# A change to a kernel

A Trainium2 kernel in raw Bass. Each change is traced through the code before it is run; then its result is given, and at the end why.

## The inputs

From the reference program:

~~~python
kernel_name = 'mk_decoder_preln_d2_seqx_r8_2e7b72'
~~~

The reference program's inputs, by name, type and shape:

~~~text
x: float32 [128, 64, 128]
ctx_1024: float32 [128, 64, 128]
mask_BxSxS2_ff0: float32 [128, 64, 64]
L0_attn_Wq: float32 [128, 1024]
L0_attn_Wkv: float32 [128, 128]
L0_attn_Wout: float32 [1024, 128]
L0_attn_bout: float32 [128]
L0_attn_rel_emb: float32 [32, 16]
L0_xattn_Wq: float32 [128, 128]
L0_xattn_bq: float32 [128]
L0_xattn_Wk: float32 [128, 128]
L0_xattn_bk: float32 [128]
L0_xattn_Wv: float32 [128, 128]
L0_xattn_bv: float32 [128]
L0_xattn_Wo: float32 [128, 128]
L0_xattn_bo: float32 [128]
L0_ffn_clip_x: float32 [1]
L0_ffn_clip_down: float32 [1]
L0_ffn_w_gate: float32 [352, 128]
L0_ffn_w_up: float32 [352, 128]
L0_ffn_w_down: float32 [128, 352]
L1_attn_norm1_w: float32 [128]
L1_attn_norm2_w: float32 [128]
L1_attn_g_wq: float32 [128, 128]
L1_attn_g_kv_down: float32 [128, 32]
L1_attn_g_k_up: float32 [32, 32]
L1_attn_g_v_up: float32 [32, 32]
L1_attn_g_wo: float32 [128, 128]
L1_attn_l_wq: float32 [128, 128]
L1_attn_l_wk: float32 [128, 32]
L1_attn_l_wv: float32 [128, 32]
L1_attn_l_wo: float32 [128, 128]
L1_xattn_Wq: float32 [128, 1024]
L1_xattn_bq: float32 [1024]
L1_xattn_Wk: float32 [128, 1024]
L1_xattn_bk: float32 [1024]
L1_xattn_Wv: float32 [128, 1024]
L1_xattn_bv: float32 [1024]
L1_xattn_Wo: float32 [1024, 128]
L1_xattn_bo: float32 [128]
L1_ffn_weight: float32 [128, 128]
L1_ffn_aux_weight1: float32 [128, 128]
L1_ffn_aux_weight2: float32 [128, 128]
L1_ffn_bias: float32 [128]
~~~

## The kernel

This version passes the check below. Parts that the changes do not touch are left out, as marked.

~~~python
from contextlib import ExitStack
import numpy as np
import concourse.bass as bass
from concourse import mybir
F32 = mybir.dt.float32
BF16 = mybir.dt.bfloat16
ALU = mybir.AluOpType
ACT = mybir.ActivationFunctionType
AX = mybir.AxisListType
P = 128
D = 128
S = 64
HEADS = 16
DH = 64
HD = 8
KVG = 4
# ... lines 17 to 19 left out
GROUP = 4
# ... lines 21 to 26 left out
CONSTS = {}
def constants():
    cols, at = [], 0
    def put(name, a):
# ... lines 31 to 37 left out
    tok = np.arange(P) % S
    j = np.arange(S)
    put("causal_add", np.where(j[None, :] > tok[:, None], np.float32(NEG), np.float32(0)))
    n = np.maximum(np.arange(2 * S - 1) - (S - 1), 0)
    nf = np.maximum(n, 1).astype(np.float32)
    large = 16 + (np.log(nf / np.float32(16)) / np.float32(np.log(128 / 16)) * 16).astype(np.int32)
    bucket = np.where(n < 16, n, np.minimum(large, 31))
    put("toeplitz", (np.arange(32)[:, None] == bucket[None, :]).astype(np.float32))
# ... lines 46 to 52 stand in the diff
        freq = tok.astype(np.float32)[:, None] * inv[None, :]
        cos = np.repeat(np.cos(freq).astype(np.float32), 2, axis=1)
        sin = np.repeat(np.sin(freq).astype(np.float32), 2, axis=1)
        sin[:, 0::2] *= -1
        put(name, np.concatenate([cos, sin], axis=1))
    return np.concatenate(cols, axis=1)
constants()
CW = sum(w for _, _, w in CONSTS.values())
def after(eng, sem, t, back=0, per=1):
    if isinstance(t, int) and t - back < 0:
        return
    eng.wait_ge(sem, (t - back + 1) * per)
def gate(k, eng):
    eng.sem_inc(k["gates"], 1)
# ... lines 67 to 70 left out
def skewed(eng, n, pieces, unroll=2):
# ... lines 72 to 86 left out
def tile_of(tensor, t):
    return tensor[:, t * D:(t + 1) * D] if isinstance(t, int) else tensor[:, bass.ds(t * D, D)]
def bcast(ap, pos, n):
    v = ap.unsqueeze(pos)
    shape = list(v.shape)
    shape[pos] = n
    return v.to_broadcast(shape)
def const(k, name):
    at, rows, width = CONSTS[name]
    return k["constant"][0:rows, at:at + width]
def allocator(nc, ctx, prefix):
    def sb(name, shape, dt=F32):
        return ctx.enter_context(nc.sbuf_tensor(f"{prefix}_{name}", shape, dt))
    def ps(name, dt=F32):
        return ctx.enter_context(nc.psum_tensor(f"{prefix}_{name}", [P, 2048 // (4 if dt == F32 else 2)], dt))
    def sem(name):
        handle = ctx.enter_context(nc.semaphore(f"{prefix}_{name}"))
        USED.add(handle.num)
        return handle
    return sb, ps, sem
# ... lines 107 to 119 left out
    sb, _, _ = allocator(k["nc"], res, "late")
# ... lines 121 to 126 left out
def load_late_weights(k, sp, loaded):
    dr = k["dram"]
# ... lines 129 to 132 left out
    for to, frm in parts:
        sp.dma_start(to, frm, allow_slow_non_contiguous=True).then_inc(loaded, 16)
    sp.wait_ge(loaded, 16 * len(parts))
def setup(k, res, first):
    nc, dr = k["nc"], k["dram"]
    sb, _, _ = allocator(nc, res, "w")
    k["constant"] = sb("constant", [P, CW])
    k["X"] = sb("x", [P, k["NT"] * D])
    k["H"] = sb("h", [P, k["NT"] * D])
    k["ones"] = sb("ones", [P, P])
# ... lines 143 to 154 stand in the diff
    k["f_wd"] = sb("f_wd", [P, 3, D], BF16)
    k["f_sg"] = sb("f_sg", [P, 3])
    k["f_su"] = sb("f_su", [P, 3])
    k["f_sd"] = sb("f_sd", [P, D])
    k["f_clip"] = sb("f_clip", [P, 2])
    k["s_w"] = [sb(f"s_w{n}", [P, D + 64]) for n in range(2)]
    k["s_wo"] = [sb(f"s_wo{n}", [P, D]) for n in range(2)]
# ... lines 162 to 171 left out
    with ExitStack() as ctx:
        sb, ps, sem = allocator(nc, ctx, "prep")
# ... lines 174 to 185 left out
        rows = sb("rows", [1, 3, D])
# ... lines 187 to 192 left out
        pa, pb, pc, pd, pe_, pf, pg, ph = [ps(f"p{n}") for n in range(8)]
        x_loaded, first_loaded = sem("x_loaded"), sem("constants_and_buckets_loaded")
        loaded, cleared, tposed, tcopied = sem("loaded"), sem("cleared"), sem("transposed"), sem("transposes_copied")
        chain, lat, rowsum, biasp, m1, m1c, m2 = (sem("quant_chain"), sem("latent_product"), sem("row_sums"),
                                                  sem("bias_product"), sem("product1"), sem("product1_copied"), sem("product2"))
        bcol, fT, fTc, fd, done = sem("bv_spread"), sem("fw_transposed"), sem("fw_copied"), sem("diag_ready"), sem("done")
        ident = const(k, "ident")
        loads = []
        def load(dst, src):
            loads.append((dst, src))
# ... lines 203 to 208 left out
        load(k["a_wo"][:, :, :], dr["L0_attn_Wout"].rearrange("(c p) n -> p c n", p=P))
        load(xwo[:, :, :], dr["L1_xattn_Wo"].rearrange("(c p) n -> p c n", p=P))
        load(k["l_bias"][:, :], dr["L1_ffn_bias"].rearrange("(p a) -> p a", a=1))
        for n, name in enumerate(("L0_attn_bout", "L0_xattn_bo", "L1_xattn_bo")):
            load(rows[0:1, n, :], dr[name].rearrange("(a n) -> a n", a=1))
        for name, dst in (("L0_xattn_Wq", "cwq"), ("L0_xattn_Wk", "cwk"), ("L0_xattn_Wv", "cwv"),
                          ("L0_xattn_Wo", "cwo"), ("L1_ffn_weight", "lw"),
# ... lines 216 to 223 stand in the diff
        for n, name in enumerate(("L0_ffn_w_gate", "L0_ffn_w_up")):
            for c, (f0, fn) in enumerate(FCH):
                load(fw[0:fn, 3 * n + c, 0:D], dr[name][f0:f0 + fn, :])
        load(fw[:, 6, :], dr["L0_ffn_w_down"])
        for n, name in enumerate(("L1_attn_norm1_w", "L1_attn_norm2_w")):
            load(nw[:, n:n + 1], dr[name].rearrange("(p a) -> p a", a=1))
        load(raw_s[0][:, 0:D], dr["L1_attn_g_wq"])
# ... lines 231 to 242 left out
        with nc.Block() as block:
            @block.sync
            def _(sp):
                sp.dma_start(*loads[0]).then_inc(first_loaded, 16)
                for to, frm in loads[2::2]:
                    sp.dma_start(to, frm, allow_slow_non_contiguous=True).then_inc(loaded, 16)
                for c0 in range(0, k["NT"], 8):
                    n = min(8, k["NT"] - c0)
                    sp.dma_start(k["X"][:, c0 * D:(c0 + n) * D].rearrange("p (t d) -> p t d", d=D),
                                 dr["x"].rearrange("(t p) d -> p t d", p=P)[:, c0:c0 + n, :]).then_inc(x_loaded, 16)
                sp.wait_ge(loaded, 16 * (len(loads) - 2))
                sp.wait_ge(x_loaded, 16 * -(-k["NT"] // 8))
# ... lines 255 to 260 left out
            def _(pool):
                pool.memset(k["ones"][:, :], 1.0).then_inc(cleared, 1)
# ... lines 263 to 270 left out
            def _(pe):
# ... lines 272 to 284 left out
                pe.transpose(pb[0:32, D:2 * D], kvd[:, :], ident).then_inc(tposed, 1)
                pe.wait_ge(tcopied, 6)
                pe.matmul(pb[:, 256:320], kvdT[:, :], kvup[:, :], start=True, stop=True).then_inc(lat, 1)
                pe.matmul(pb[:, 384:512], sq["la1"][:, :], sq["lwT"][:, :], start=True, stop=True).then_inc(m1, 1)
# ... lines 289 to 297 left out
                pe.matmul(pa[:, 0:D], sq["lm"][:, :], sq["la2"][:, :], start=True, stop=True).then_inc(m2, 1)
# ... lines 299 to 305 left out
                pe.matmul(ph[:, 3 * D:4 * D], k["ones"][:, :], fdiag[:, :], start=True, stop=True).then_inc(fT, 1)
            @block.vector
            def _(dve):
                dve.wait_ge(first_loaded, 32)
                dve.wait_ge(biasp, 1)
                causal = const(k, "causal_add")
                for e in range(2):
                    for n, bank in enumerate((pc, pd)):
                        src = bank[:, :].rearrange("p (j h e) -> p h j e", h=8, e=2)[:, :, :, e]
                        dve.scalar_tensor_tensor(out=k["a_bias"][:, e, :, n * 32:n * 32 + 32], in0=src, scalar=float(DH) ** 0.5,
                                                 in1=bcast(causal[:, n * 32:n * 32 + 32], 1, 8),
                                                 op0=ALU.mult, op1=ALU.add)
# ... lines 318 to 326 stand in the diff
                dve.tensor_copy(kvdT[:, :], pb[0:32, D:2 * D]).then_inc(tcopied, 1)
                dve.tensor_scalar(cbvB[:, :], k["ones"][:, :], cbv[:, 0:1], None, ALU.mult).then_inc(bcol, 1)
                dve.tensor_tensor(xbvB[:, :, :], bcast(k["ones"][:, :], 1, 8), bcast(xbv[:, :], 2, P), ALU.mult).then_inc(bcol, 1)
                dve.wait_ge(m1, 1)
                dve.tensor_copy(sq["lm"][:, :], pb[:, 384:512]).then_inc(m1c, 1)
                c = [0]
                def link(ins):
# ... lines 334 to 353 left out
                dve.tensor_scalar(fdiag[:, :], ident, fscale[:, 6:7], None, ALU.mult).then_inc(fd, 1)
# ... lines 355 to 361 left out
                dve.wait_ge(m2, 1)
# ... lines 363 to 369 left out
def new_norm(nc, ctx, prefix):
    sb, ps, sem = allocator(nc, ctx, prefix + "n")
    return {"stats": sb("stats", [P, 2, 6]), "mv": sb("mv", [P, 2, 2]), "ve": sb("ve", [P, 2]), "rstd": sb("rstd", [P, 2]),
            "xn": sb("xn", [P, 2, D]), "xT": sb("xT", [P, 2, P]),
            "stats_done": sem("stats"), "mv_done": sem("mean_var"), "ve_done": sem("var_eps"), "rstd_done": sem("rstd"),
            "xn_done": sem("normed"), "xT_psum": sem("xT_psum"), "xT_done": sem("xT")}
def norm_measure(k, norm, dve, src, t, s):
    dve.bn_stats(norm["stats"][:, s, :], src).then_inc(norm["stats_done"], 1)
    after(dve, norm["stats_done"], t)
    after(dve, norm["rstd_done"], t, 2)
    gate(k, dve)
    dve.bn_aggr(norm["mv"][:, s, :], norm["stats"][:, s, :]).then_inc(norm["mv_done"], 1)
def norm_rsqrt(k, norm, pool, t, s):
    after(pool, norm["mv_done"], t)
    pool.tensor_tensor(norm["ve"][:, s:s + 1], norm["mv"][:, s, 1:2], k["eps_ln"][:, :], ALU.add).then_inc(norm["ve_done"], 1)
    after(pool, norm["ve_done"], t)
    after(pool, norm["xn_done"], t, 2)
    pool.tensor_tensor(norm["rstd"][:, s:s + 1], norm["ve"][:, s:s + 1], k["neg_half"][:, 0:1], ALU.pow).then_inc(norm["rstd_done"], 1)
def norm_apply(norm, dve, src, t, s):
    after(dve, norm["rstd_done"], t)
    after(dve, norm["xT_psum"], t, 2)
    dve.tensor_scalar(norm["xn"][:, s, :], src, norm["mv"][:, s, 0:1], norm["rstd"][:, s:s + 1],
                      ALU.subtract, ALU.mult).then_inc(norm["xn_done"], 1)
def wide_self_attention(k):
    nc, NT, X = k["nc"], k["NT"], k["X"]
    ident = const(k, "ident")
    scale = float(DH) ** -0.5
    with ExitStack() as ctx:
        sb, ps, sem = allocator(nc, ctx, "sa")
        norm = new_norm(nc, ctx, "sa")
        qT = sb("qT", [P, 2, 8, P])
        kT = sb("kT", [P, 2, P])
        vx = sb("vx", [P, 4, 2, DH])
        sc = sb("sc", [P, 2, 2, 8, S])
        mx = sb("mx", [P, 2, 16])
        sm = sb("sm", [P, 2, 16])
        rs = sb("rs", [P, 2, 16])
        pt = sb("pt", [P, 2, 2, 4, 2, S])
        oT = sb("oT", [P, 2, 2, 4, P])
        xb = sb("xb", [P, 2, D])
        misc = ps("misc")
# ... lines 411 to 413 left out
        yy = ps("yy")
        q_psum, q_done, kv_psum, k_done, v_done = sem("q_psum"), sem("q"), sem("kv_psum"), sem("k"), sem("v")
        s_psum, biased, max_done, shifted = sem("scores_psum"), sem("scores"), sem("row_max"), sem("shifted")
        exp_done, sum_done, inv_done, prob_done = sem("exp"), sem("row_sum"), sem("inverse"), sem("probs")
        p_psum, p_done, o_psum, o_done = sem("probsT_psum"), sem("probsT"), sem("outT_psum"), sem("outT")
        y_psum, xb_done, x_done = sem("y_psum"), sem("x_plus_bias"), sem("x")
        with nc.Block() as block:
            @block.tensor
            def _(pe):
                def turn(t, four):
# ... lines 424 to 428 left out
                def key_value(t, four):
                    s = four % 2
                    xT = norm["xT"]
# ... lines 432 to 447 left out
                def scores(t, four):
# ... lines 449 to 458 left out
                def turn_probs(t, four):
# ... lines 460 to 490 left out
                def turned(t, four):
                    s = four % 2
                    after(act, norm["xT_psum"], t)
                    after(act, q_psum, t, 2, per=2)
                    act.activation(norm["xT"][:, s, :], misc[:, 0:P], ACT.Copy).then_inc(norm["xT_done"], 1)
# ... lines 496 to 508 left out
                def exponent(t, four):
                    s = four % 2
                    after(act, shifted, t)
                    act.activation(sc[:, s, :, :, :], sc[:, s, :, :, :], ACT.Exp).then_inc(exp_done, 1)
# ... lines 513 to 527 left out
                def measure(t, four):
                    norm_measure(k, norm, dve, tile_of(X, t), t, four % 2)
                def apply(t, four):
                    norm_apply(norm, dve, tile_of(X, t), t, four % 2)
# ... lines 532 to 550 left out
                def residual(t, four):
                    s = four % 2
                    after(dve, y_psum, t)
                    after(dve, xb_done, t)
                    dve.tensor_tensor(tile_of(X, t), yy[:, 0:D], xb[:, s, :], ALU.add).then_inc(x_done, 1)
                def copy_x(t, four):
                    s = four % 2
                    after(dve, x_done, t, 2)
                    dve.tensor_tensor(xb[:, s, :], tile_of(X, t), k["a_row"][:, :], ALU.add).then_inc(xb_done, 1)
# ... lines 560 to 562 left out
                def rsqrt(t, four):
                    norm_rsqrt(k, norm, pool, t, four % 2)
                def normalise(t, four):
                    s = four % 2
                    after(pool, inv_done, t)
                    v = sc[:, s, :, :, :].rearrange("p e c j -> p (e c) j")
                    pool.tensor_tensor(v, v, bcast(rs[:, s, :], 2, S), ALU.mult).then_inc(prob_done, 1)
                skewed(pool, NT, [(0, rsqrt), (2, normalise)], 4)
def wide_cross_attention(k):
    nc, NT, X = k["nc"], k["NT"], k["X"]
    ident = const(k, "ident")
    scale = float(DH) ** -0.5
    with ExitStack() as ctx:
        sb, ps, sem = allocator(nc, ctx, "xa")
        norm = new_norm(nc, ctx, "xa")
        cx = sb("cx", [P, 2, D])
        cT = sb("cT", [P, 2, P])
        qT = sb("qT", [P, 2, 8, P])
        kT = sb("kT", [P, 2, 8, P])
        vx = sb("vx", [P, 4, 2, 4, 2, DH])
        sc = sb("sc", [P, 2, 2, 8, S])
        mx = sb("mx", [P, 2, 16])
        sm = sb("sm", [P, 2, 16])
        rs = sb("rs", [P, 2, 16])
        pt = sb("pt", [P, 2, 2, 4, 2, S])
        oT = sb("oT", [P, 2, 2, 4, P])
        xb = sb("xb", [P, 2, D])
        misc = ps("misc")
# ... lines 591 to 593 left out
        yy = ps("yy")
        ctx_in = [sem(f"ctx_in{s}") for s in range(2)]
        cT_psum, cT_done = sem("cT_psum"), sem("cT")
        q_psum, q_done, k_psum, k_done, v_psum, v_done = sem("q_psum"), sem("q"), sem("k_psum"), sem("k"), sem("v_psum"), sem("v")
        s_psum, max_done, shifted = sem("scores_psum"), sem("row_max"), sem("shifted")
        exp_done, sum_done, inv_done, prob_done = sem("exp"), sem("row_sum"), sem("inverse"), sem("probs")
        p_psum, p_done, o_psum, o_done = sem("probsT_psum"), sem("probsT"), sem("outT_psum"), sem("outT")
        y_psum, xb_done, x_done = sem("y_psum"), sem("x_plus_bias"), sem("x")
        with nc.Block() as block:
            @block.sync
            def _(sp):
                def load(t, s):
                    after(sp, cT_psum, t, 2)
                    src = k["dram"]["ctx_1024"]
                    src = src[t * P:(t + 1) * P, :] if isinstance(t, int) else src[bass.ds(t * P, P), :]
                    sp.dma_start(cx[:, s, :], src).then_inc(ctx_in[s], 16)
                skewed(sp, NT, [(0, load)])
            @block.tensor
            def _(pe):
# ... lines 613 to 650 left out
                def scores(t, four):
# ... lines 652 to 661 left out
                def turn_probs(t, four):
# ... lines 663 to 670 left out
                def attend(t, four):
# ... lines 672 to 683 left out
                def output(t, four):
# ... lines 685 to 692 left out
            def _(act):
                def turned(t, four):
# ... lines 695 to 699 left out
                def values(t, four):
                    after(act, o_psum, t, 4)
                    for order in range(2):
                        act.wait_ge(v_psum, t * 2 + order + 1)
                        act.activation(vx[:, four, order, :, :, :].rearrange("p m e d -> p (m e d)"), oo[order][:, :], ACT.Copy).then_inc(v_done, 1)
                def exponent(t, four):
                    s = four % 2
                    after(act, shifted, t, per=2)
                    act.activation(sc[:, s, :, :, :], sc[:, s, :, :, :], ACT.Exp, scale=scale).then_inc(exp_done, 1)
                def probsT(t, four):
# ... lines 710 to 714 left out
                def outT(t, four):
# ... lines 716 to 722 left out
            def _(dve):
                def measure(t, four):
                    norm_measure(k, norm, dve, tile_of(X, t), t, four % 2)
                def apply(t, four):
                    norm_apply(norm, dve, tile_of(X, t), t, four % 2)
# ... lines 728 to 741 left out
                def softmax(t, four):
                    s = four % 2
                    after(dve, s_psum, t)
                    for e in range(2):
                        dve.tensor_reduce(mx[:, s, 8 * e:8 * e + 8], qs[e][:, :].rearrange("p (c j) -> p c j", j=S),
                                          AX.X, ALU.max).then_inc(max_done, 1)
                    after(dve, p_psum, t, 2, per=2)
                    for e in range(2):
                        dve.wait_ge(max_done, t * 2 + e + 1)
                        dve.tensor_tensor(sc[:, s, e, :, :], qs[e][:, :].rearrange("p (c j) -> p c j", j=S),
                                          bcast(mx[:, s, 8 * e:8 * e + 8], 2, S), ALU.subtract).then_inc(shifted, 1)
                def sums(t, four):
                    s = four % 2
                    after(dve, exp_done, t)
                    dve.tensor_reduce(sm[:, s, :], sc[:, s, :, :, :].rearrange("p e c j -> p (e c) j"), AX.X, ALU.add).then_inc(sum_done, 1)
                    after(dve, sum_done, t)
                    after(dve, prob_done, t, 2)
                    dve.reciprocal(rs[:, s, :], sm[:, s, :]).then_inc(inv_done, 1)
                def residual(t, four):
                    s = four % 2
                    after(dve, y_psum, t)
                    after(dve, xb_done, t)
                    dve.tensor_tensor(tile_of(X, t), yy[:, 0:D], xb[:, s, :], ALU.add).then_inc(x_done, 1)
                def copy_x(t, four):
                    s = four % 2
                    after(dve, x_done, t, 2)
                    dve.tensor_tensor(xb[:, s, :], tile_of(X, t), k["x_row"][:, :], ALU.add).then_inc(xb_done, 1)
                skewed(dve, NT, [(4, residual), (2, softmax), (0, measure), (3, copy_x), (2, sums), (1, queries), (0, apply), (1, keys)], 4)
            @block.gpsimd
            def _(pool):
                def rsqrt(t, four):
                    norm_rsqrt(k, norm, pool, t, four % 2)
                def normalise(t, four):
                    s = four % 2
                    after(pool, inv_done, t)
                    v = sc[:, s, :, :, :].rearrange("p e c j -> p (e c) j")
                    pool.tensor_tensor(v, v, bcast(rs[:, s, :], 2, S), ALU.mult).then_inc(prob_done, 1)
                skewed(pool, NT, [(0, rsqrt), (2, normalise)], 4)
# ... lines 780 to 984 stand in the diff
    NG = NT // GROUP
    GW = GROUP * P
    with ExitStack() as ctx:
        sb, ps, sem = allocator(nc, ctx, "ff")
        HT = sb("hidden", [P, 3, NT * P])
        identb = sb("identb", [P, P], BF16)
        amax = sb("amax", [P, 3])
# ... lines 992 to 1003 left out
        def scale_steps(dve, n, top_ready):
            dve.wait_ge(top_ready, 1)
            dve.tensor_scalar(sig[:, n:n + 1], sig[:, n:n + 1], 1.0, None, ALU.add).then_inc(scales[n], 1)
            dve.wait_ge(scales[n], 1)
            dve.reciprocal(sig[:, n:n + 1], sig[:, n:n + 1]).then_inc(scales[n], 1)
            dve.wait_ge(scales[n], 2)
            dve.scalar_tensor_tensor(out=sact[:, n:n + 1], in0=sig[:, n:n + 1], scalar=1.0 / QMAX, in1=alltop[:, n:n + 1],
                                     op0=ALU.mult, op1=ALU.mult).then_inc(scales[n], 1)
            dve.wait_ge(scales[n], 3)
            dve.reciprocal(sinv[:, n:n + 1], sact[:, n:n + 1]).then_inc(scales[n], 1)
        e_done, top_done, all_done, cleared = sem("exp_clip"), sem("top"), sem("all_top"), sem("cleared")
        with nc.Block() as block:
            @block.scalar
            def _(act):
                act.activation(sig[:, :], k["f_clip"][:, :], ACT.Exp, scale=-1.0).then_inc(e_done, 1)
                act.activation(identb[:, :], ident, ACT.Copy)
            @block.vector
            def _(dve):
# ... lines 1022 to 1030 left out
                def apply(g, s):
# ... lines 1032 to 1046 left out
            def _(pool):
                def rsqrt(g, s):
# ... lines 1049 to 1056 left out
        with ExitStack() as c2:
# ... lines 1058 to 1065 left out
            r1, r2, q_done, t_psum, t_done = sem2("clip_high"), sem2("rounded"), sem2("quantised"), sem2("xT_psum"), sem2("xT")
# ... lines 1067 to 1070 left out
            with nc.Block() as block:
# ... lines 1072 to 1106 left out
                def _(pe):
                    def turn(g, s):
# ... lines 1109 to 1122 left out
                def _(act):
                    def turned(g, s):
                        after(act, t_psum, g)
                        after(act, u_psum, g, 2, per=3)
                        act.activation(xqT[:, s, :], tp[s][:, 0:GW], ACT.Copy).then_inc(t_done, 1)
# ... lines 1128 to 1181 left out
    nc, NT, X, H = k["nc"], k["NT"], k["X"], k["H"]
    ident = const(k, "ident")
    groups = const(k, "group_of_row")
    mask = const(k, "mask_local" if local else "mask_global")
    rope = const(k, "rope_local" if local else "rope_global")
    w, wo = k["s_w"][local], k["s_wo"][local]
    VW = HD + 1
    NQK = HEADS + KVG
    with ExitStack() as ctx:
        sb, ps, sem = allocator(nc, ctx, "lo" if local else "gl")
# ... lines 1192 to 1202 left out
        qT = sb("qT", [P, 2, 2, 4, S])
        kz = sb("kz", [P, 2, 2, KVG, S])
        vz = sb("vz", [P, 4, 2, 2, 2, VW])
        pr = sb("pr", [P, 2, 8, 2, S])
        rs = sb("rs", [P, 2, HEADS])
        o = sb("o", [P, 2, HEADS, HD])
        oT = sb("oT", [P, 2, P])
        hsum = sb("hsum", [P, 2, D])
        misc, qkv, tq, tk, av, yy = ps("misc"), ps("qkv"), ps("tq"), ps("tk"), ps("av"), ps("yy")
        ss = [ps("ss0"), ps("ss1")]
# ... lines 1213 to 1225 left out
                def turn(t, four):
                    s = four % 2
                    after(pe, sg["normed"], t)
                    after(pe, sg["hT"], t, 1)
                    pe.transpose(misc[:, 0:P], hn[:, s, :], ident).then_inc(sg["hT_psum"], 1)
# ... lines 1231 to 1266 left out
                def turn_out(t, four):
                    s = four % 2
                    after(pe, sg["out"], t)
                    after(pe, sg["hsum"], t, 1)
                    pe.transpose(yy[:, 0:P], o[:, s, :, :].rearrange("p h d -> p (h d)"), ident).then_inc(sg["outT_psum"], 1)
                def output(t, four):
                    s = four % 2
                    after(pe, sg["outT"], t)
                    pe.matmul(yy[:, P:2 * P], oT[:, s, :], wo[:, :], start=True, stop=True).then_inc(sg["y_psum"], 1)
# ... lines 1276 to 1280 left out
                def turned(t, four):
                    s = four % 2
                    after(act, sg["hT_psum"], t)
                    after(act, sg["qkv_psum"], t, 2)
                    act.activation(hT[:, s, :], misc[:, 0:P], ACT.Copy).then_inc(sg["hT"], 1)
# ... lines 1286 to 1314 left out
                def outT(t, four):
                    s = four % 2
                    after(act, sg["outT_psum"], t)
                    act.activation(oT[:, s, :], yy[:, 0:P], ACT.Copy).then_inc(sg["outT"], 1)
# ... lines 1319 to 1446 left out
                def rsqrt(t, four):
                    s = four % 2
                    after(pool, sg["var_eps"], t)
                    after(pool, sg["hidden"], t, 2)
                    pool.tensor_tensor(rstd[:, s:s + 1], ve[:, s:s + 1], k["neg_half"][:, 0:1], ALU.pow).then_inc(sg["rstd"], 1)
# ... lines 1452 to 1464 left out
def last_layer(k):
    nc, NT, X = k["nc"], k["NT"], k["X"]
    NG, GW = NT // GROUP, GROUP * P
    ident = const(k, "ident")
    with ExitStack() as ctx:
        sb, ps, sem = allocator(nc, ctx, "la")
        stats, mv = sb("stats", [P, 2, GROUP, 6]), sb("mv", [P, 2, GROUP, 2])
        ve, rstd = sb("ve", [P, 2, GROUP]), sb("rstd", [P, 2, GROUP])
        xn = sb("xn", [P, 2, GROUP, D])
        xT = sb("xT", [P, 2, GW])
# ... lines 1475 to 1480 left out
        xT_psum, xT_done, y_psum, tanh_done, back_psum = sem("xT_psum"), sem("xT"), sem("y_psum"), sem("tanh"), sem("back_psum")
# ... lines 1482 to 1504 left out
                def turned(g, s):
                    after(act, xT_psum, g)
                    after(act, y_psum, g, 2)
                    act.activation(xT[:, s, :], turned_ps[s][:, :], ACT.Copy).then_inc(xT_done, 1)
# ... lines 1509 to 1530 left out
                def residual(g, s):
                    after(dve, back_psum, g)
                    landed(dve, stored, g, s, 2)
                    x = X[:, g * GW:(g + 1) * GW] if isinstance(g, int) else X[:, bass.ds(g * GW, GW)]
                    dve.tensor_tensor(out[:, s, :], back_ps[s][:, :], x, ALU.add).then_inc(out_done, 1)
# ... lines 1536 to 1571 left out
def kernel(**inputs):
# ... lines 1573 to 1576 left out
    for name, a in list(inputs.items()) + [("constants", constants())]:
# ... lines 1578 to 1581 left out
        dram["mask" if name.startswith("mask") else name] = nc.dram_tensor(
# ... lines 1583 to 1585 left out
    dram["out"] = nc.dram_tensor("out_dram", (tokens, D), F32, kind="ExternalOutput").ap()
# ... lines 1587 to 1589 left out
~~~

## The check

Each version is built for the chip and then run in the instruction-level simulator with its race detector on. The run must end, and the outputs must be finite and agree with the reference within bounds. A version can fail by a data race, a semaphore race, a deadlock, NaN or inf, wrong values, a read of memory that it has not written, or a refusal by the build. The simulator fills memory that was never written with NaN and refuses most reads of bytes that still belong to an earlier tile.

## Change 1, to the kernel above

~~~diff
--- before.py
+++ after.py
@@ -46,7 +46,7 @@
     dist = np.arange(-S, S)[:, None] - j[None, :]
     for name, drop in (("mask_global", dist < 0), ("mask_local", (dist < 0) | (dist >= WINDOW))):
         put(name, np.where(drop & (np.arange(P)[:, None] >= S), np.float32(DROPPED), np.float32(0)))
-    put("head_of_row", ((np.arange(P) // HD % 8)[:, None] == np.arange(8)[None, :]).astype(np.float32))
+    put("head_of_quarter", ((np.arange(P) // HD % 4)[:, None] == np.arange(4)[None, :]).astype(np.float32))
     put("group_of_row", ((np.arange(32) // HD)[:, None] == np.arange(4)[None, :]).astype(np.float32))
     for name, base in (("rope_global", 1000000.0), ("rope_local", 10000.0)):
         inv = (np.float32(1.0) / np.float32(base) ** (np.arange(0, HD, 2, dtype=np.float32) / np.float32(HD))).astype(np.float32)
@@ -143,12 +143,12 @@
     k["neg_half"] = sb("neg_half", [P, 32])
     k["eps_ln"], k["eps_rms"], k["eps_qk"] = sb("eps_ln", [P, 1]), sb("eps_rms", [P, 1]), sb("eps_qk", [P, 32])
     k["gates"] = res.enter_context(nc.semaphore("gates"))
-    k["c_wq"] = sb("c_wq", [P, 2, 2, 64])
-    k["c_wk"] = sb("c_wk", [P, 2, 2, 64])
+    k["c_wq"] = sb("c_wq", [P, D])
+    k["c_wk"] = sb("c_wk", [P, D])
     k["c_wv"] = sb("c_wv", [P, D])
     k["c_wo"] = sb("c_wo", [P, D])
-    k["c_bq"] = sb("c_bq", [P, 2])
-    k["c_bk"] = sb("c_bk", [P, 2])
+    k["c_bq"] = sb("c_bq", [P, 1])
+    k["c_bk"] = sb("c_bk", [P, 1])
     k["c_row"] = sb("c_row", [P, D])
     k["f_wg"] = sb("f_wg", [P, FF], BF16)
     k["f_wu"] = sb("f_wu", [P, FF], BF16)
@@ -216,8 +216,7 @@
                           ("L1_ffn_aux_weight1", "la1"), ("L1_ffn_aux_weight2", "la2")):
             load(sq[dst][:, :], dr[name])
         for name, dst in (("L0_xattn_bq", k["c_bq"]), ("L0_xattn_bk", k["c_bk"])):
-            for c in range(2):
-                load(dst[c * 64:c * 64 + 64, :], dr[name].rearrange("(g r) -> r g", g=2))
+            load(dst[:, :], dr[name].rearrange("(p a) -> p a", a=1))
         load(cbv[:, :], dr["L0_xattn_bv"].rearrange("(p a) -> p a", a=1))
         for n, name in enumerate(("L0_ffn_clip_x", "L0_ffn_clip_down")):
             load(k["f_clip"][:, n:n + 1], dr[name].rearrange("(a n) -> a n", a=1).to_broadcast([P, 1]))
@@ -318,9 +317,9 @@
                 dve.wait_ge(loaded, 16 * (len(loads) - 2))
                 dve.wait_ge(cleared, 8)
                 dve.wait_ge(tposed, 1)
-                for dup in range(2):
-                    dve.tensor_copy(k["c_wq"][:, :, dup, :], pa[:, 0:D].rearrange("p (g r) -> p g r", g=2))
-                    dve.tensor_copy(k["c_wk"][:, :, dup, :], pa[:, D:2 * D].rearrange("p (g r) -> p g r", g=2))
+                dve.tensor_copy(k["c_wq"][:, :], pa[:, 0:D])
+                dve.tensor_copy(k["c_wk"][:, :], pa[:, D:2 * D])
+                dve.tensor_scalar(k["c_bq"][:, :], k["c_bq"][:, :], float(HD) ** -0.5, None, ALU.mult)
                 dve.tensor_copy(k["c_wv"][:, :], pa[:, 2 * D:3 * D]).then_inc(tcopied, 3)
                 dve.tensor_copy(k["c_wo"][:, :], pa[:, 3 * D:4 * D]).then_inc(tcopied, 1)
                 dve.tensor_copy(sq["lwT"][:, :], pb[:, 0:D]).then_inc(tcopied, 1)
@@ -780,205 +779,205 @@
 def narrow_cross_attention(k):
     nc, NT, X = k["nc"], k["NT"], k["X"]
     ident = const(k, "ident")
-    heads = const(k, "head_of_row")
+    quarter = const(k, "head_of_quarter")
     scale = float(HD) ** -0.5
-    VW = HD + 1
     with ExitStack() as ctx:
         sb, ps, sem = allocator(nc, ctx, "ca")
         norm = new_norm(nc, ctx, "ca")
         cx = sb("cx", [P, 2, D])
-        cT = sb("cT", [P, 2, P])
+        xcT = sb("xcT", [P, 2, 2 * P])
         mask = sb("mask", [P, 2, S])
-        qz = sb("qz", [P, 2, 2, P])
-        kt = sb("kt", [P, 2, 2, S])
-        kz = sb("kz", [P, 2, 2, 8, S])
-        vz = sb("vz", [P, 2, 8, 2, 2, VW])
-        sc = sb("sc", [P, 2, HEADS, S])
+        qT = sb("qT", [P, 2, P])
+        kT = sb("kT", [P, 2, P])
+        kz = sb("kz", [P, 2, 4, P])
+        vz = sb("vz", [P, 4, 2, 8, 32])
+        vo = sb("vo", [P, 2, 32])
+        sc = sb("sc", [P, 4, HEADS, S])
         mx = sb("mx", [P, 2, HEADS])
-        rs = sb("rs", [P, 2, HEADS])
         pt = sb("pt", [P, 2, 8, P])
-        o = sb("o", [P, 2, HEADS, HD])
+        rden = sb("rden", [P, 2, P])
         oT = sb("oT", [P, 2, P])
-        xb = sb("xb", [P, 2, D])
-        misc, misc2 = ps("misc"), ps("misc2")
-        ss = [ps("ss0"), ps("ss1")]
+        m1, m2 = ps("m1"), ps("m2")
         pp = [ps("pp0"), ps("pp1")]
-        av, yy = ps("av"), ps("yy")
+        ss = ctx.enter_context(nc.psum_tensor("ca_ss", [P, 4, 512], F32))
+        num, den = ss[:, 0, 256:384], ss[:, 0, 384:512]
         ctx_in = [sem(f"ctx_in{s}") for s in range(2)]
         mask_in = [sem(f"mask_in{s}") for s in range(2)]
         zeroed, one = sem("zeroed"), sem("ones")
-        cT_psum, cT_done, q_psum, q_done, k_done, kz_done = (sem("cT_psum"), sem("cT"), sem("qk_psum"), sem("q"),
-                                                             sem("k"), sem("k_blocks"))
-        v_psum, v_done, s_psum, biased, max_done, shifted = (sem("v_psum"), sem("v"), sem("scores_psum"), sem("scores"),
-                                                             sem("row_max"), sem("shifted"))
+        xT_psum, xT_done, qkv_psum, q_done, k_done, kz_done = (sem("xcT_psum"), sem("xcT"), sem("qkv_psum"), sem("q"),
+                                                               sem("k"), sem("k_blocks"))
+        v_done, s_psum, biased, max_done, shifted = (sem("v"), sem("scores_psum"), sem("scores"), sem("row_max"), sem("shifted"))
         exp_done, p_psum, p_done, a_psum, inv_done, o_done = (sem("exp"), sem("probsT_psum"), sem("probsT"),
-                                                              sem("av_psum"), sem("inverse"), sem("out"))
-        oT_psum, oT_done, y_psum, xb_done, x_done = (sem("outT_psum"), sem("outT"), sem("y_psum"),
-                                                     sem("x_plus_bias"), sem("x"))
+                                                              sem("outT_psum"), sem("inverse"), sem("outT"))
+        y_psum, x_done = sem("y_psum"), sem("x")
         with nc.Block() as block:
             @block.sync
             def _(sp):
                 def load(t, s):
                     at = slice(t * P, (t + 1) * P) if isinstance(t, int) else bass.ds(t * P, P)
-                    after(sp, cT_psum, t, 2)
+                    after(sp, xT_psum, t, 2)
                     sp.dma_start(cx[:, s, :], k["dram"]["ctx_1024"][at, :]).then_inc(ctx_in[s], 16)
                     after(sp, biased, t, 2, per=2)
                     sp.dma_start(mask[:, s, :], k["dram"]["mask"][at, :]).then_inc(mask_in[s], 16)
                 skewed(sp, NT, [(0, load)])
             @block.tensor
             def _(pe):
-                def turn(t, s):
+                def turn(t, four):
+                    s = four % 2
                     after(pe, norm["xn_done"], t)
                     landed(pe, ctx_in, t, s)
-                    after(pe, cT_done, t, 1)
-                    after(pe, v_done, t, 2, per=4)
-                    pe.transpose(misc[:, 0:P], norm["xn"][:, s, :], ident).then_inc(norm["xT_psum"], 1)
-                    pe.transpose(misc[:, P:2 * P], cx[:, s, :], ident).then_inc(cT_psum, 1)
-                def project(t, s):
-                    after(pe, norm["xT_done"], t)
-                    after(pe, cT_done, t)
-                    after(pe, q_done, t, 1, per=4)
-                    after(pe, k_done, t, 1, per=4)
-                    for g in range(2):
-                        pe.matmul(misc2[:, g * P:(g + 1) * P], k["c_wq"][:, g, :, :].rearrange("p a b -> p (a b)"), norm["xT"][:, s, :],
-                                  start=True, stop=True)
-                    for g in range(2):
-                        last = pe.matmul(misc2[:, (2 + g) * P:(3 + g) * P], k["c_wk"][:, g, :, :].rearrange("p a b -> p (a b)"),
-                                         cT[:, s, :], start=True, stop=True)
-                    last.then_inc(q_psum, 1)
-                def project_values(t, s):
-                    pe.wait_ge(cT_done, min(t + 2, NT) if isinstance(t, int) else t + 2)
-                    after(pe, v_done, t, 1, per=4)
-                    pe.matmul(misc[:, 2 * P:3 * P], cT[:, s, :], k["c_wv"][:, :], start=True, stop=True).then_inc(v_psum, 1)
-                def scores(t, s):
-                    after(pe, q_done, t, per=4)
-                    for g in range(2):
-                        pe.wait_ge(kz_done, t * 2 + g + 1)
-                        after(pe, biased, t, 1, per=2)
-                        pe.matmul(ss[g][:, :], qz[:, s, g, :], kz[:, s, g, :, :].rearrange("p h j -> p (h j)"),
-                                  start=True, stop=True).then_inc(s_psum, 1)
-                def turn_probs(t, s):
+                    after(pe, xT_done, t, 1)
+                    after(pe, x_done, t, 7)
+                    pe.transpose(m1[:, 0:P], norm["xn"][:, s, :], ident).then_inc(norm["xT_psum"], 1)
+                    pe.transpose(m1[:, P:2 * P], cx[:, s, :], ident).then_inc(xT_psum, 1)
+                def project(t, four):
+                    s = four % 2
+                    after(pe, xT_done, t)
+                    after(pe, q_done, t, 1)
+                    after(pe, k_done, t, 1)
+                    after(pe, v_done, t, 1, per=2)
+                    pe.matmul(m2[:, 0:P], k["c_wq"][:, :], xcT[:, s, 0:P], start=True, stop=True)
+                    pe.matmul(m2[:, P:2 * P], k["c_wk"][:, :], xcT[:, s, P:2 * P], start=True, stop=True)
+                    for b in range(2):
+                        for r in range(2):
+                            last = pe.matmul(m2[r * 64:r * 64 + 64, (2 + b) * P:(3 + b) * P], xcT[:, s, P + b * 64:P + b * 64 + 64],
+                                             k["c_wv"][:, :], start=True, stop=True)
+                    last.then_inc(qkv_psum, 1)
+                def scores(t, four):
+                    s = four % 2
+                    after(pe, q_done, t)
+                    after(pe, kz_done, t)
+                    after(pe, biased, t, 1, per=2)
+                    after(pe, o_done, t, 4)
+                    gate(k, pe)
+                    for g in range(4):
+                        for b in range(2):
+                            r, i = slice(g * 32, g * 32 + 32), slice(b * 64, b * 64 + 64)
+                            last = pe.matmul(ss[i, g, 0:256], qT[r, s, i], kz[r, s, :, i], start=True, stop=True)
+                    last.then_inc(s_psum, 1)
+                def attend(t, four):
+                    s = four % 2
+                    after(pe, v_done, t, per=2)
+                    after(pe, p_done, t, per=2)
+                    after(pe, o_done, t, 1)
+                    pe.wait_ge(biased, min(t + 4, NT) * 2 if isinstance(t, int) else (t + 4) * 2)
+                    gate(k, pe)
+                    for b in range(2):
+                        for q in range(2):
+                            for c in range(4):
+                                i = slice(b * 64, b * 64 + 64)
+                                pe.matmul(num[c * 32:c * 32 + 32, i], vz[:, four, b, 2 * c + q, :], pt[:, s, 2 * c + q, i],
+                                          start=(q == 0), stop=(q == 1))
+                    for q in range(2):
+                        for c in range(4):
+                            last = pe.matmul(den[c * 32:c * 32 + 32, :], vo[:, q, :], pt[:, s, 2 * c + q, :],
+                                             start=(q == 0), stop=(q == 1))
+                    last.then_inc(a_psum, 1)
+                def turn_probs(t, four):
                     after(pe, exp_done, t)
                     for b in range(2):
                         after(pe, p_done, t, 1, per=2)
                         for n in range(4):
                             h = 8 * b + 2 * n
                             last = pe.transpose(pp[b][:, n * P:(n + 1) * P],
-                                                sc[:, s, h:h + 2, :].rearrange("p a b -> p (a b)"), ident)
+                                                sc[:, four, h:h + 2, :].rearrange("p a b -> p (a b)"), ident)
                         last.then_inc(p_psum, 1)
-                def attend(t, s):
-                    after(pe, v_done, t, per=4)
-                    after(pe, p_done, t, per=2)
-                    after(pe, o_done, t, 1)
-                    for n in range(8):
-                        for b in range(2):
-                            r = slice(b * 64, b * 64 + 64)
-                            last = pe.matmul(av[r, n * 2 * VW:(n + 1) * 2 * VW], pt[:, s, n, r],
-                                             vz[:, s, n, b, :, :].rearrange("p e d -> p (e d)"), start=True, stop=True)
-                    last.then_inc(a_psum, 1)
-                def turn_out(t, s):
+                def output(t, four):
+                    s = four % 2
                     after(pe, o_done, t)
                     after(pe, x_done, t, 1)
-                    pe.transpose(yy[:, 0:P], o[:, s, :, :].rearrange("p h d -> p (h d)"), ident).then_inc(oT_psum, 1)
-                def output(t, s):
-                    after(pe, oT_done, t)
-                    pe.matmul(yy[:, P:2 * P], oT[:, s, :], k["c_wo"][:, :], start=True, stop=True).then_inc(y_psum, 1)
-                pe.wait_ge(zeroed, 3)
-                pe.wait_ge(one, 2)
-                skewed(pe, NT, [(6, turn_out), (5, turn_probs), (6, output), (2, project), (3, project_values), (5, attend),
-                                (3, scores), (1, turn)])
+                    pe.wait_ge(xT_done, min(t + 7, NT) if isinstance(t, int) else t + 7)
+                    pe.matmul(m1[:, 2 * P:3 * P], oT[:, s, :], k["c_wo"][:, :], start=True, stop=False)
+                    pe.matmul(m1[:, 2 * P:3 * P], k["ones"][0:1, :], k["c_row"][0:1, :], start=False, stop=True).then_inc(y_psum, 1)
+                pe.wait_ge(zeroed, 2)
+                pe.wait_ge(one, 4)
+                skewed(pe, NT, [(3, scores), (2, project), (1, turn), (6, attend), (5, turn_probs), (7, output)], 4)
             @block.scalar
             def _(act):
-                def turned(t, s):
-                    after(act, cT_psum, t)
-                    after(act, v_psum, t, 2)
-                    act.activation(norm["xT"][:, s, :], misc[:, 0:P], ACT.Copy).then_inc(norm["xT_done"], 1)
-                    act.activation(cT[:, s, :], misc[:, P:2 * P], ACT.Copy).then_inc(cT_done, 1)
-                def values(t, s):
-                    after(act, v_psum, t)
-                    after(act, a_psum, t, 2)
-                    for b in range(2):
-                        for e in range(2):
-                            act.activation(vz[e * 64:e * 64 + 64, s, :, b, e, 0:HD],
-                                           misc[b * 64:b * 64 + 64, 2 * P:3 * P].rearrange("p (n e d) -> p n e d", n=8, e=2)[:, :, e, :],
-                                           ACT.Copy).then_inc(v_done, 1)
-                def exponent(t, s):
+                def turned(t, four):
+                    s = four % 2
+                    after(act, xT_psum, t)
+                    after(act, qkv_psum, t, 2)
+                    act.activation(xcT[:, s, :], m1[:, 0:2 * P], ACT.Copy).then_inc(xT_done, 1)
+                def queries_keys(t, four):
+                    s = four % 2
+                    after(act, qkv_psum, t)
+                    after(act, kz_done, t, 2)
+                    act.activation(kT[:, s, :], m2[:, P:2 * P], ACT.Identity, bias=k["c_bk"][:, 0:1]).then_inc(k_done, 1)
+                    after(act, s_psum, t, 2)
+                    act.activation(qT[:, s, :], m2[:, 0:P], ACT.Identity, bias=k["c_bq"][:, 0:1], scale=scale).then_inc(q_done, 1)
+                def values(t, four):
+                    after(act, a_psum, t, 4)
+                    for r in range(2):
+                        rows = slice(r * 64, r * 64 + 64)
+                        act.activation(vz[rows, four, :, :, :].rearrange("p b (c q) w -> p b c q w", q=2)[:, :, :, 0, r * HD:r * HD + HD],
+                                       m2[rows, 2 * P:4 * P].rearrange("p (b c q e d) -> p b c q e d", b=2, q=2, e=2, d=HD)[:, :, :, 0, r, :],
+                                       ACT.Copy)
+                        act.activation(vz[rows, four, :, :, :].rearrange("p b (c q) w -> p b c q w", q=2)[:, :, :, 1, 16 + r * HD:16 + r * HD + HD],
+                                       m2[rows, 2 * P:4 * P].rearrange("p (b c q e d) -> p b c q e d", b=2, q=2, e=2, d=HD)[:, :, :, 1, r, :],
+                                       ACT.Copy).then_inc(v_done, 1)
+                def exponent(t, four):
                     after(act, shifted, t)
-                    act.activation(sc[:, s, :, :], sc[:, s, :, :], ACT.Exp).then_inc(exp_done, 1)
-                def probsT(t, s):
+                    act.activation(sc[:, four, :, :], sc[:, four, :, :], ACT.Exp).then_inc(exp_done, 1)
+                def probsT(t, four):
+                    s = four % 2
                     after(act, a_psum, t, 2)
                     for b in range(2):
                         act.wait_ge(p_psum, t * 2 + b + 1)
                         act.activation(pt[:, s, 4 * b:4 * b + 4, :].rearrange("p a b -> p (a b)"), pp[b][:, :], ACT.Copy).then_inc(p_done, 1)
-                def outT(t, s):
-                    after(act, oT_psum, t)
-                    act.activation(oT[:, s, :], yy[:, 0:P], ACT.Copy).then_inc(oT_done, 1)
-                def queries_keys(t, s):
-                    after(act, q_psum, t)
-                    after(act, kz_done, t, 2, per=2)
-                    after(act, s_psum, t, 2, per=2)
-                    v = misc2[:, :].rearrange("p (w g b i) -> p w g b i", w=2, g=2, b=2)
-                    for b in range(2):
-                        r = slice(b * 64, b * 64 + 64)
-                        for g in range(2):
-                            act.activation(kt[r, s, g, :], v[r, 1, g, b, :], ACT.Identity, bias=k["c_bk"][r, g:g + 1]).then_inc(k_done, 1)
-                    for b in range(2):
-                        r = slice(b * 64, b * 64 + 64)
-                        for g in range(2):
-                            act.activation(qz[r, s, g, b * S:b * S + S], v[r, 0, g, b, :], ACT.Identity, bias=k["c_bq"][r, g:g + 1]).then_inc(q_done, 1)
-                act.wait_ge(zeroed, 3)
-                act.wait_ge(one, 2)
-                skewed(act, NT, [(6, outT), (5, probsT), (2, queries_keys), (3, values), (4, exponent), (1, turned)])
+                act.wait_ge(zeroed, 2)
+                act.wait_ge(one, 4)
+                skewed(act, NT, [(2, queries_keys), (2, values), (1, turned), (4, exponent), (5, probsT)], 4)
             @block.vector
             def _(dve):
-                def measure(t, s):
-                    norm_measure(k, norm, dve, tile_of(X, t), t, s)
-                def apply(t, s):
-                    norm_apply(norm, dve, tile_of(X, t), t, s)
-                def softmax(t, s):
+                def measure(t, four):
+                    norm_measure(k, norm, dve, tile_of(X, t), t, four % 2)
+                def apply(t, four):
+                    norm_apply(norm, dve, tile_of(X, t), t, four % 2)
+                def softmax(t, four):
+                    s = four % 2
                     landed(dve, mask_in, t, s)
-                    after(dve, p_psum, t, 2, per=2)
-                    for g in range(2):
-                        dve.wait_ge(s_psum, t * 2 + g + 1)
-                        dve.scalar_tensor_tensor(out=sc[:, s, 8 * g:8 * g + 8, :], in0=ss[g][:, :].rearrange("p (h j) -> p h j", j=S),
-                                                 scalar=scale, in1=bcast(mask[:, s, :], 1, 8),
-                                                 op0=ALU.mult, op1=ALU.add).then_inc(biased, 1)
+                    after(dve, p_psum, t, 4, per=2)
+                    after(dve, s_psum, t)
+                    for n in range(2):
+                        dve.tensor_tensor(sc[:, four, 8 * n:8 * n + 8, :].rearrange("p (a h) j -> p a h j", a=2),
+                                          ss[:, 2 * n:2 * n + 2, 0:256].rearrange("p a (h j) -> p a h j", j=S),
+                                          bcast(bcast(mask[:, s, :], 1, 4), 1, 2), ALU.add).then_inc(biased, 1)
                     after(dve, biased, t, per=2)
-                    dve.tensor_reduce(mx[:, s, :], sc[:, s, :, :], AX.X, ALU.max).then_inc(max_done, 1)
-                    after(dve, max_done, t)
-                    dve.tensor_tensor(sc[:, s, :, :], sc[:, s, :, :], bcast(mx[:, s, :], 2, S), ALU.subtract).then_inc(shifted, 1)
-                def normalise(t, s):
+                    after(dve, shifted, t, 2)
+                    dve.tensor_reduce(mx[:, s, :], sc[:, four, :, :], AX.X, ALU.max).then_inc(max_done, 1)
+                def normalise(t, four):
+                    s = four % 2
                     after(dve, a_psum, t)
-                    v = av[:, 0:HEADS * VW].rearrange("p (h d) -> p h d", d=VW)
-                    dve.reciprocal(rs[:, s, :], v[:, :, HD]).then_inc(inv_done, 1)
+                    dve.reciprocal(rden[:, s, :], den).then_inc(inv_done, 1)
                     after(dve, inv_done, t)
-                    after(dve, oT_psum, t, 2)
-                    dve.tensor_tensor(o[:, s, :, :], v[:, :, 0:HD], bcast(rs[:, s, :], 2, HD), ALU.mult).then_inc(o_done, 1)
-                def residual(t, s):
+                    after(dve, y_psum, t, 2)
+                    dve.tensor_tensor(oT[:, s, :], num, rden[:, s, :], ALU.mult).then_inc(o_done, 1)
+                def residual(t, four):
                     after(dve, y_psum, t)
-                    after(dve, xb_done, t)
-                    dve.tensor_tensor(tile_of(X, t), yy[:, P:2 * P], xb[:, s, :], ALU.add).then_inc(x_done, 1)
-                def copy_x(t, s):
-                    dve.tensor_tensor(xb[:, s, :], tile_of(X, t), k["c_row"][:, :], ALU.add).then_inc(xb_done, 1)
-                dve.memset(qz[:, :, :, :], 0.0).then_inc(zeroed, 1)
-                dve.memset(vz[:, :, :, :, :, :], 0.0).then_inc(zeroed, 1)
-                dve.memset(kz[:, :, :, :, :], 0.0).then_inc(zeroed, 1)
-                dve.wait_ge(zeroed, 3)
+                    dve.tensor_tensor(tile_of(X, t), m1[:, 2 * P:3 * P], tile_of(X, t), ALU.add).then_inc(x_done, 1)
+                dve.memset(vz[:, :, :, :, :], 0.0).then_inc(zeroed, 1)
+                dve.memset(vo[:, :, :], 0.0).then_inc(zeroed, 1)
+                dve.wait_ge(zeroed, 2)
                 for e in range(2):
-                    v = vz[e * 64:e * 64 + 64, :, :, :, e, HD].rearrange("p s n b -> p (s n) b")
-                    dve.memset(v, 1.0).then_inc(one, 1)
-                skewed(dve, NT, [(4, softmax), (6, residual), (0, measure), (1, apply), (5, copy_x), (5, normalise)])
+                    for q in range(2):
+                        at = (2 * q + e) * HD
+                        dve.memset(vo[e * 64:e * 64 + 64, q, at:at + HD], 1.0).then_inc(one, 1)
+                skewed(dve, NT, [(8, residual), (0, measure), (3, softmax), (6, normalise), (0, apply)], 4)
             @block.gpsimd
             def _(pool):
-                def rsqrt(t, s):
-                    norm_rsqrt(k, norm, pool, t, s)
-                def blocks(t, s):
-                    after(pool, k_done, t, per=4)
-                    after(pool, s_psum, t, 2, per=2)
-                    for g in range(2):
-                        pool.tensor_tensor(kz[:, s, g, :, :], bcast(kt[:, s, g, :], 1, 8), bcast(heads, 2, S), ALU.mult).then_inc(kz_done, 1)
-                pool.wait_ge(zeroed, 3)
-                skewed(pool, NT, [(0, rsqrt), (2, blocks)])
+                def shift(t, four):
+                    s = four % 2
+                    after(pool, max_done, t)
+                    pool.tensor_tensor(sc[:, four, :, :], sc[:, four, :, :], bcast(mx[:, s, :], 2, S), ALU.subtract).then_inc(shifted, 1)
+                def rsqrt(t, four):
+                    norm_rsqrt(k, norm, pool, t, four % 2)
+                def blocks(t, four):
+                    s = four % 2
+                    after(pool, k_done, t)
+                    after(pool, s_psum, t, 2)
+                    pool.tensor_tensor(kz[:, s, :, :], bcast(kT[:, s, :], 1, 4), bcast(quarter, 2, P), ALU.mult).then_inc(kz_done, 1)
+                skewed(pool, NT, [(4, shift), (0, rsqrt), (2, blocks)], 4)
 def ffn(k):
     nc, NT, X, H = k["nc"], k["NT"], k["X"], k["H"]
     ident = const(k, "ident")
~~~

### Trace

1. The diff in order.
- The constant `head_of_row` (8 columns) becomes `head_of_quarter` (4 columns).
- `c_wq` and `c_wk` become [128,128]; `c_bq` and `c_bk` become [128,1].
- Each bias takes one load instead of two.
- Setup copies the weights straight from `pa` and scales `c_bq` in place.
- `narrow_cross_attention` gets new or reshaped tiles: `xcT`, `qT`, `kT`, `kz`, `vz` (4 slots), `vo`, `sc` (4 slots), `rden`. Its banks are `m1`, `m2`, `pp0`, `pp1` and a four-bank `ss` whose bank 0 also holds `num` and `den`.
- PE, ACT, DVE and Pool bodies are rewritten with unroll 4. The softmax shift moves to Pool, and the bias goes through a matmul.

2. Setup. `loaded` is awaited at `16 * (len(loads) - 2)`, which follows the shorter list. DVE passes that wait before scaling `c_bq`. ACT computes scale·q + scale·bq, and softmax no longer multiplies, so the mask stays unscaled as before. The old copies took `pa` columns as (g r), so the plain copy carries the same columns. No printed line still uses `head_of_row`; omitted lines cannot be checked.

3. Space. 4 single banks plus 4 in `ss` make 8. The narrow SBUF tiles grow from about 35 to 44 KiB. The wide cross layer takes more: `qT` 8, `kT` 8, `vx` 16, `sc` 8, `pt` 8 and `oT` 8 KiB.

4. Score layout. Feature f belongs to head f//8. For g=3, rows 96..127, `kz[r, s, h, i]` keeps features with f//8%4 == h. `ss[i, g, 0:256]` thus holds heads 12..15 by 64 keys. Softmax n=1 puts banks 2 and 3 into heads 8..15 as (a h), which matches. Each operand has 3 free dims. Row tiles g=0..3 write banks 0..3, one each; the b halves share a row tile but use different column tiles. The Trainium skill's tensor engine page allows tile positions at 0/32/64/96, so partition 96 is legal.

5. Value layout. Project writes V of batch b at partitions 0..63 and again at 64..127. `values` with r=1, q=1 puts head 4c+3 into columns 24..31 of pair 2c+1, rows 64..127. `pt` pair 2c+q has rows (e, j) with e the head's parity. Output row w = (2q+e)*8+d is the feature within quadrant c. Unused `vz` columns come from the memset. `vo` has ones at the same places, so `den` is the head's sum repeated for each feature. `oT` is then already features by tokens.

6. Do the `start` flags in bank 0 wipe a partial sum? The Trainium skill's PSUM page says that a start clears the bits of the bank in the quadrants written. In `num`, b=0: q=0 for c=0..3, then q=1 for each c. Between a quadrant's q=0 and q=1 only other quadrants are started. b=1 and `den` start after the former group of that quadrant is complete. Cleared bits do not alter finished data. The sums survive.

7. Can PE write bank 0 while DVE reads it? At step u PE does `scores(u-3)`, then `attend(u-6)`. With t=0, attend waits `biased` ≥ 8, so tiles 0..3 have been read. `scores(4)` waits `o_done` ≥ 1, so `normalise(0)` has finished with `num` and `den`. `attend(1)` waits `o_done` ≥ 1 as well. In the tail `min(t + 4, NT)` caps the count at the last tile. Every handover is ordered.

8. Bank `m1`. `turn(7)` waits `x_done` ≥ 1, which is `residual(0)`. `output(0)` waits `xT_done` ≥ 7, so ACT has read turns 0..6; turn 6 is the last turn before it. `turn(t)` also waits `xT_done` of t-1. The two output matmuls are adjacent: start on the first, none on the second, same columns. `ones[0:1]` by `c_row[0:1]` adds the bias row. `c_row` was added per token before, so row 0 holds the needed values.

9. Bank `m2` has one writer, PE, and one reader, ACT. `project(t)` waits `q_done`, `k_done` and 2t of `v_done`. `values` increments once per r, so 2 per tile, and the first activation of each r sits ahead on ACT, a strict FIFO. `pp[b]` waits `p_done` of t-1 in full.

10. SBUF slots.
- `xcT`: `qkv_psum` t-2.
- `kT`: `kz_done` t-2. `qT`: `s_psum` t-2. `kz`: `s_psum` t-2.
- `vz`: `a_psum` t-4. `pt`: `a_psum` t-2. `oT`: `y_psum` t-2.
- `sc`: `p_psum` t-4, per=2. `mx`: `shifted` t-2, in front of the reduce.
- Pool's shift waits `max_done`, the exponent waits `shifted`, the transpose waits `exp_done`.
- `rden` is written and read by DVE, with `inv_done` between.
Pool touches only SBUF.

11. First reads. `vz` and `vo` zeros give `zeroed` = 2. DVE waits for 2, then four memsets of ones give `one` = 4; PE and ACT await both. Pool no longer reads zeroed tiles, so its dropped wait loses nothing. The unused `norm["xT"]` has no reader. `norm["xT_psum"]` is still incremented, and `norm_apply` needs it.

12. Deadlock, step u.
- PE `scores(u-3)` needs q and kz from step u-1 and `o_done(u-7)` from DVE step u-1.
- `turn(u-1)` needs `xn_done(u-1)` from step u-1 and `x_done(u-8)`, first on DVE at step u, whose `y_psum` came at PE step u-1.
- `attend(u-6)` needs `biased(u-3)`, whose scores were issued earlier in this PE step.
- ACT `values(u-2)` needs `attend(u-6)`. That needs `probsT(u-6)` from ACT step u-1, so no cycle forms.
- `output(u-7)` needs `turned(u-1)`, behind `values` on ACT and released by the attend ahead of output.
- `shift(u-4)` needs the reduce of DVE step u-1; `apply(u)` needs `rsqrt(u)` behind it on Pool.
- Sync issues the context of u-1 behind the mask of u-2, which needs `biased(u-4)`, done at step u-1.
In a steady loop `t + 7` equals u, never past NT.

13. `residual` reads and writes its X tile in place on DVE; `measure` and `apply` of that tile are ordered before it through `xn_done`, which `turn` awaits on PE ahead of the `output` whose `y_psum` `residual` awaits. `gate` only increments `gates`, on which no printed line waits.

14. Weighing. No fault was met. The riskiest new access is `num`/`den` sharing bank 0 with the scores; it is closed by `after(pe, o_done, t, 4)` and the wait on `biased` in `attend`. Remaining doubt lies in the omitted body of `skewed` with lags up to 8, and in small-tile matmul rules of the builder. The forecast is a pass.

Verdict before the run: it passes the check (chance of passing: 79 in 100).

### Result

The version passed the check.

## Why change 1 passed

A near version failed with a data race:

~~~text
PsumBankConflict: PSUM bank conflict (core 0): PE WRITE(ca_m1) and the earlier DVE READ(ca_m1) both use PSUM bank 0, partitions 0-31, and nothing orders them: the earlier instruction is DVE instruction #1336 and engine PE is only synchronized with DVE instructions through #1335.
Prior Instruction I-4538 : DVE TensorTensor wait:S[ca_y_psum]>=60 out=[dt.float32@w_x_set+7552:[[8192, 128], [1, 128]]] in=[dt.float32@ca_m1_set+256:[[512, 128], [1, 128]], dt.float32@w_x_set+7552:[[8192, 128], [1, 128]]] op=AluOpType.add  update:S[ca_x]++1
[cut]
~~~

From that version to this one:

~~~diff
--- before.py
+++ after.py
@@ -886,4 +886,5 @@
                     s = four % 2
                     after(pe, o_done, t)
+                    after(pe, x_done, t, 1)
                     pe.wait_ge(xT_done, min(t + 7, NT) if isinstance(t, int) else t + 7)
                     pe.matmul(m1[:, 2 * P:3 * P], oT[:, s, :], k["c_wo"][:, :], start=True, stop=False)
~~~

`output` writes `m1[:, 2 * P:3 * P]`, which `residual` of the previous tile reads on DVE. The line that holds it is `after(pe, x_done, t, 1)` in `output`, the only line the near version lacks.

In the steady part, `turn` alone would cover this. At step u, `turn(u-1)` waits `after(pe, x_done, t, 7)`, so `x_done` is at least u-7, and it stands ahead of `output(u-7)`.

The message's `w_x_set+7552` is 59*128, and its row of 8192 gives NT = 64. The last turn, tile 63, runs at step 64. At steps 65 and 66 the `biased` waits of `attend` (126, then 128) still reach softmax 62 and 63. These stand behind residual 57 and 58 on DVE.

At step 67 `min(t + 4, NT)` adds nothing. `output(60)` then waits for `o_done` at 61, from normalise 60 in DVE step 66, and for `xT_done` at 64, which says nothing of residual 59. Residual 59 is DVE's next instruction: `wait:S[ca_y_psum]>=60`, #1336, with PE synchronized through #1335. The PE side is likely the first matmul of `output(60)`, since the message does not name it.

The deciding rule, in the message and the Trainium skill's PSUM page, is that two engines on the same bank and quadrant must be ordered.

On a chip. No chip run of this version is shown, and a pass in the simulator leaves that open.

The trace in hindsight. The forecast was right. Step 11 gives a loose reason: the old Pool code never read a zeroed tile, it wrote `kz`, which DVE had cleared. The new code does not clear `kz`, so the dropped wait still loses nothing. The deciding place was only partly closed. Step 8 orders `m1` by "`turn(7)` waits `x_done` ≥ 1", which covers output against residual only while turns still run. It never cites `after(pe, x_done, t, 1)` in `output`, the sole cover from output 60 on. Step 14 names `num`/`den` in bank 0 as the riskiest access, while the near failure lies in `m1`. Step 7 did test its own tail; step 8 did not. Step 8's claim about row 0 of `c_row` rests on left-out setup lines, and steps 7 and 12 on the left-out body of `skewed`. The pass settles these for the simulator only, and step 14's doubt about small-tile matmul rules for the build.

To carry over. When a skewed pipeline shares a PSUM bank between stages, check each write-after-read again in the drain, where earlier stages have stopped and a `min(..., NT)` wait no longer grows. Find the wait that the writing stage itself carries.
